# A change to a kernel

A Trainium2 kernel in raw Bass. Each change is traced through the code before it is run; then its result is given, and at the end why.

## The inputs

The reference program's inputs, by name, type and shape:

~~~text
x: float32 [3125, 256]
src: int32 [50000]
dst: int32 [50000]
edge_type_2: int32 [50000]
edge_weight: float32 [50000]
L0_gnn_W_src: float32 [256, 256]
L0_gnn_W_dst: float32 [256, 256]
L0_gnn_att_src: float32 [2, 8, 32]
L0_gnn_att_dst: float32 [2, 8, 32]
L0_gnn_bias: float32 [256]
L0_gnn_ln1_g: float32 [256]
L0_gnn_ln1_b: float32 [256]
L0_gnn_ln2_g: float32 [256]
L0_gnn_ln2_b: float32 [256]
L0_gnn_ffn_W1: float32 [1024, 256]
L0_gnn_ffn_b1: float32 [1024]
L0_gnn_ffn_W2: float32 [256, 1024]
L0_gnn_ffn_b2: float32 [256]
L0_ffn_gate_w: float32 [256, 16]
L0_ffn_gate_b: float32 [16]
L0_ffn_w1: float32 [16, 256, 512]
L0_ffn_b1: float32 [16, 512]
L0_ffn_w2: float32 [16, 512, 256]
L0_ffn_b2: float32 [16, 256]
L0_ffn_gamma: float32 [256]
L0_ffn_beta: float32 [256]
~~~

## The kernel

This version passes the check below. Parts that the changes do not touch are left out, as marked.

~~~python
import concourse.bass as bass
from concourse import mybir
from contextlib import ExitStack
P = 128
N_NODES = 3125
BLOCKS = -(-N_NODES // P)
ROWS = BLOCKS * P
N_EDGES = 50000
EDGE_TILES = -(-N_EDGES // P)
D = 256
KD = D // P
H, C = 8, 32
# ... lines 13 to 15 left out
EXPERTS, FE = 16, 512
KE = FE // P
EPS = 1e-5
LOT = 8
LOTS = 4
STEP = LOTS * LOT
CHUNKS = P // H
PER_CHUNK = -(-(EDGE_TILES + BLOCKS) // CHUNKS)
SLOTS = CHUNKS * PER_CHUNK
STEPS = SLOTS // STEP
SLOT_GROUPS = -(-SLOTS // P)
SCAN = PER_CHUNK * P
# ... lines 28 to 34 stand in the diff
bf16 = mybir.dt.bfloat16
u32 = mybir.dt.uint32
i32 = mybir.dt.int32
ALU = mybir.AluOpType
ACT = mybir.ActivationFunctionType
AX = mybir.AxisListType.X
def take(eng, sem, n=1):
    eng.wait_ge(sem, n)
    eng.sem_inc(sem, -n)
class Chain:
    def __init__(self, eng, sem):
        self.eng, self.sem, self.n = eng, sem, 0
    def __call__(self, ins):
        ins.then_inc(self.sem, 1)
        self.n += 1
        self.eng.wait_ge(self.sem, self.n)
    def also(self, ins):
        ins.then_inc(self.sem, 1)
        self.n += 1
    def close(self):
        self.eng.wait_ge(self.sem, self.n)
        self.eng.sem_inc(self.sem, -self.n)
        self.n = 0
def numbers(nc, eng, row, most):
    _, got = nc.values_load_multi_w_load_instructions(
        row, engines=[eng.engine], min_val=0, max_val=most,
        skip_runtime_bounds_check_because="the numbers are clamped on the chip when they are made")
    return got
def build(nc, a, out, scratch, stages=9):
    ctx = ExitStack()
    with ctx:
        def sem(name):
            return ctx.enter_context(nc.semaphore(name))
        def sb(name, shape, dt=fp32):
            return ctx.enter_context(nc.sbuf_tensor(name, shape, dt))
        banks = [ctx.enter_context(nc.psum_tensor(f"bank{i}", [P, 512], fp32)) for i in range(8)]
        ident = sb("ident", [P, P])
        ones = sb("ones", [P, P])
        before = sb("before", [P, P])
        lane = sb("lane", [P, P])
        part = sb("part", [P, 1])
        heads = sb("heads", [P, KD, H])
        arena = sb("arena", [P, 44000])
        def at(off, *dims, dt=fp32):
            n = 1
            for d in dims:
                n *= d
            assert off + n <= 44000, (off, n)
            v = arena[:, off:off + n]
            if dt != fp32:
                v = v.bitcast(dt)
            if len(dims) == 2:
                v = v.rearrange("p (a b) -> p a b", b=dims[1])
            elif len(dims) == 3:
                v = v.rearrange("p (a b c) -> p a b c", b=dims[1], c=dims[2])
            return v
# ... lines 91 to 93 left out
        dve_step = sem("dve_step")
# ... lines 95 to 97 left out
        PW = D + 4 * H
# ... lines 99 to 106 left out
        stats = at(o, BLOCKS, 6); o += BLOCKS * 6
        mean = at(o, BLOCKS); o += BLOCKS
        rstd = at(o, BLOCKS); o += BLOCKS
        tmp1 = at(o, BLOCKS); o += BLOCKS
# ... lines 111 to 130 left out
        def stats_to_scales(v, link, st, mn, rs, t, n_out):
            link(v.tensor_tensor(mn, st[:, :, 1], st[:, :, 4], ALU.add))
            link(v.tensor_tensor(t, st[:, :, 1], st[:, :, 4], ALU.subtract))
            link(v.tensor_scalar(mn, mn, 0.5, None, ALU.mult))
            link(v.tensor_tensor(t, t, t, ALU.mult))
            link(v.tensor_tensor(rs, st[:, :, 2], st[:, :, 5], ALU.add))
            link(v.tensor_scalar(rs, rs, 1.0 / D, EPS, ALU.mult, ALU.add))
            return v.scalar_tensor_tensor(out=rs, in0=t, scalar=0.25, in1=rs, op0=ALU.mult, op1=ALU.add)
        with nc.Block() as block:
            @block.sync
            def _(sp):
# ... lines 142 to 147 left out
                sp.dma_start(scratch["xs"].rearrange("(t p) d -> p t d", p=P), xs).then_inc(s_store, 16)
                sp.dma_start(scratch["xln"].rearrange("(t p) d -> p t d", p=P), xb).then_inc(s_store, 16)
                sp.dma_start(scratch["s"].rearrange("(t p) d -> p t d", p=P), sd[:, :, 0:2 * H]).then_inc(s_store, 16)
                sp.wait_ge(s_store, 48)
            @block.gpsimd
            def _(g):
# ... lines 154 to 162 left out
                link.also(g.affine_select(out=ident[:, :], in_=ident[:, :], compare_op=ALU.not_equal, fill=1.0,
                                          base=0, pattern=[[-1, P]], channel_multiplier=1))
                link.also(g.affine_select(out=before[:, :], in_=before[:, :], compare_op=ALU.is_gt, fill=0.0,
                                          base=0, pattern=[[1, P]], channel_multiplier=-1))
                link(g.affine_select(out=heads[:, :, :], in_=heads[:, :, :], compare_op=ALU.is_ge, fill=0.0,
                                     base=0, pattern=[[P, KD], [-C, H]], channel_multiplier=1))
                link(g.affine_select(out=heads[:, :, :], in_=heads[:, :, :], compare_op=ALU.is_ge, fill=0.0,
                                     base=C - 1, pattern=[[-P, KD], [C, H]], channel_multiplier=-1))
                link.close()
                g.sem_inc(s_const, 1)
            @block.vector
            def _(v):
# ... lines 175 to 181 left out
                v.sem_inc(s_attm, 1)
# ... lines 183 to 185 left out
                v.wait_ge(dve_step, link.n)
                stats_to_scales(v, link, stats, mean, rstd, tmp1, 1).then_inc(s_var, 1)
                v.wait_ge(s_v, 1)
                v.tensor_copy(wv[:, :, D:], banks[7][:, 0:KD * 4 * H].rearrange("p (k n) -> p k n", k=KD)).then_inc(s_vc, 1)
# ... lines 190 to 192 left out
                v.sem_inc(s_xlfree, GROUP)
                with v.Fori(0, BLOCKS // GROUP) as g:
                    for j in range(GROUP):
                        b = bass.ds(g * GROUP + j, 1)
                        take(v, s_xlfree)
                        v.tensor_scalar(xl[:, j, :], xb[:, b, :], mean[:, b], rstd[:, b],
                                        ALU.subtract, ALU.mult).then_inc(s_xl, 1)
# ... lines 200 to 208 left out
                v.sem_inc(s_tab, 1)
            @block.scalar
            def _(s):
                s.wait_ge(s_var, 1)
                s.activation(rstd, rstd, ACT.Sqrt).then_inc(s_std, 1)
                def turned_copy(j):
                    take(s, s_tr)
                    s.activation(xt[:, j, :, :], turn_slot(j), ACT.Copy).then_inc(s_xt, 1)
                def projected_copy(g, j):
                    take(s, s_pj)
                    s.activation(proj[:, bass.ds(g * GROUP + j, 1), :], banks[3 + j][:, 0:PW], ACT.Copy).then_inc(s_pjfree, 1)
# ... lines 220 to 226 left out
                s.sem_inc(s_projd, 1)
            @block.tensor
            def _(pe):
                pe.wait_ge(s_attm, 1)
                for m in range(KD):
                    for w, (wt, c0) in enumerate(((wsrc, 0), (wdst, T))):
                        for k in range(KD):
                            last = pe.matmul(banks[7][:, m * 4 * H + w * 2 * H: m * 4 * H + (w + 1) * 2 * H],
# ... lines 235 to 239 left out
                def turn(j):
                    take(pe, s_xl)
                    for k in range(KD):
                        last = pe.transpose(turn_slot(j)[:, k, :], xl[:, j, k * P:(k + 1) * P], ident[:, :])
                    last.then_inc(s_tr, 1)
                def project(j):
# ... lines 246 to 248 left out
                    for k in range(KD):
                        last = pe.matmul(banks[3 + j][:, 0:PW], xt[:, j, k, :], wv[:, k, :], start=(k == 0), stop=(k == KD - 1))
# ... lines 251 to 442 left out
                def turned_copy(h):
                    for q in range(2):
                        take(s, s_hott)
                        s.activation(hotT[:, h % 2, q * 512:(q + 1) * 512], banks[2 * (h % 2) + q][:, :], ACT.Copy).then_inc(s_hotc, 1)
# ... lines 447 to 455 left out
                def turn(h):
                    take(pe, s_hot)
                    for q in range(2):
                        for j in range(4):
                            last = pe.transpose(banks[2 * (h % 2) + q][:, j * P:(j + 1) * P],
                                                hot[:, h % 2, (4 * q + j) * P:(4 * q + j + 1) * P], ident[:, :])
                        last.then_inc(s_hott, 1)
# ... lines 463 to 505 left out
        with nc.Block() as block:
# ... lines 507 to 587 left out
            def _(pe):
                with pe.Fori(0, PER_CHUNK // 2) as i:
                    for u in range(2):
                        take(pe, s_pack)
                        for w in range(2):
                            last = pe.transpose(banks[u][:, w * P:(w + 1) * P], pack[:, u, w, :], ident[:, :])
# ... lines 594 to 617 left out
        with nc.Block() as block:
# ... lines 619 to 641 left out
            def _(v):
# ... lines 643 to 647 left out
                def weigh(i, h):
# ... lines 649 to 652 left out
                    rows = xg[:, h * LOT:(h + 1) * LOT, 0:D].rearrange("p s (h c) -> p s h c", c=C)
# ... lines 654 to 659 left out
                def add(h, blocks):
                    for j in range(LOT):
# ... lines 662 to 667 left out
                        if j % HB == HB - 1:
                            v.wait_ge(dve_step, link.n)
                            v.sem_inc(s_partfree, 1)
# ... lines 671 to 696 left out
        x1 = at(2 * BLOCKS * D, BLOCKS, D)
        x0 = at(3 * BLOCKS * D, BLOCKS, D)
        o = 4 * BLOCKS * D
        stats = at(o, BLOCKS, 6); o += BLOCKS * 6
        mean = at(o, BLOCKS); o += BLOCKS
        rstd = at(o, BLOCKS); o += BLOCKS
        tmp1 = at(o, BLOCKS); o += BLOCKS
# ... lines 704 to 734 left out
        def spread(vec):
            return vec.unsqueeze(1).to_broadcast([P, BLOCKS, D])
        def all_stats(v, link, rows):
            for b in range(BLOCKS):
                link.also(v.bn_stats(stats[:, b, :], rows[:, b, :]))
            v.wait_ge(dve_step, link.n)
            return stats_to_scales(v, link, stats, mean, rstd, tmp1, 1)
        half = GT // 2
        with nc.Block() as block:
            @block.sync
            def _(sp):
                sp.dma_start(h1, scratch["xs"].rearrange("(t p) d -> p t d", p=P)).then_inc(s_nin, 16)
                sp.dma_start(xln, scratch["xln"].rearrange("(t p) d -> p t d", p=P)).then_inc(s_nin, 16)
# ... lines 748 to 751 left out
                sp.dma_start(scratch["x1"].rearrange("(t p) d -> p t d", p=P), x1).then_inc(s_x1st, 16)
                sp.wait_ge(s_xn, 1)
                sp.dma_start(scratch["xn"].rearrange("(t p) d -> p t d", p=P), h1).then_inc(s_x1st, 16)
                sp.wait_ge(s_x1st, 32)
            @block.scalar
            def _(s):
                for n in range(6):
                    s.dma_start(vecs[:, n, :], a["vecs"][n:n + 1, :].to_broadcast([P, D])).then_inc(s_fw, 16)
                s.dma_start(fb1, a["ffn_b1"]).then_inc(s_fw, 16)
                s.wait_ge(s_var1, 1)
                s.activation(rstd, rstd, ACT.Sqrt).then_inc(s_std1, 1)
                s.wait_ge(s_fw, 16 * 9)
                with s.Fori(0, BLOCKS // GROUP) as i:
                    for q in range(3):
                        take(s, s_ft)
                        n = min(4, KD * GROUP - 4 * q)
                        s.activation(fturn[:, 4 * q:4 * q + n, :], banks[q][:, 0:n * P].rearrange("p (n e) -> p n e", e=P),
                                     ACT.Copy).then_inc(s_ftc, 1)
                    for f in range(KF):
                        for u in range(2):
                            take(s, s_up)
                            s.activation(fmid[:, f, u * half:(u + 1) * half], banks[3 + u][:, 0:half], ACT.Gelu,
                                         bias=fb1[:, f:f + 1]).then_inc(s_gelu, 1)
                s.wait_ge(s_var2, 1)
                s.activation(rstd, rstd, ACT.Sqrt).then_inc(s_std2, 1)
                s.wait_ge(s_var3, 1)
                s.activation(rstd, rstd, ACT.Sqrt).then_inc(s_std3, 1)
            @block.vector
            def _(v):
# ... lines 781 to 803 left out
                v.sem_inc(s_downfree, 2)
                with v.Fori(0, BLOCKS // GROUP) as i:
# ... lines 806 to 808 left out
                    v.wait_ge(dve_step, link.n)
                    link(v.tensor_tensor(hs, hs, vecs[:, 1, :].unsqueeze(1).to_broadcast([P, GROUP, D]), ALU.mult))
                    link(v.tensor_tensor(hs, hs, vecs[:, 2, :].unsqueeze(1).to_broadcast([P, GROUP, D]), ALU.add))
                    v.sem_inc(s_hs, 1)
                    for j in range(GROUP):
                        take(v, s_down)
                        link(v.tensor_tensor(x1[:, bass.ds(i * GROUP + j, 1), :], banks[5 + j % 2][:, 0:D], hs[:, j, :], ALU.add))
                        v.sem_inc(s_downfree, 1)
                    link.close()
                link(v.tensor_tensor(x1, x1, spread(vecs[:, 5, :]), ALU.add))
                all_stats(v, link, x1).then_inc(s_var2, 1)
                v.wait_ge(s_std2, 1)
                link(v.reciprocal(rstd, rstd))
                for b in range(BLOCKS):
                    link.also(v.tensor_scalar(x1[:, b, :], x1[:, b, :], mean[:, b:b + 1], rstd[:, b:b + 1], ALU.subtract, ALU.mult))
                v.wait_ge(dve_step, link.n)
                link(v.tensor_tensor(x1, x1, spread(vecs[:, 3, :]), ALU.mult))
                link(v.tensor_tensor(x1, x1, spread(vecs[:, 4, :]), ALU.add))
                link(v.tensor_tensor(x1, x1, x0, ALU.add))
                v.sem_inc(s_x1, 1)
                all_stats(v, link, x1).then_inc(s_var3, 1)
                v.wait_ge(s_std3, 1)
                link(v.reciprocal(rstd, rstd))
                for b in range(BLOCKS):
                    link.also(v.tensor_scalar(h1[:, b, :], x1[:, b, :], mean[:, b:b + 1], rstd[:, b:b + 1], ALU.subtract, ALU.mult))
                link.close()
                v.sem_inc(s_xn, 1)
            @block.tensor
            def _(pe):
                pe.wait_ge(s_fw, 16 * 9)
                with pe.Fori(0, BLOCKS // GROUP) as i:
                    take(pe, s_hs)
                    for n in range(KD * GROUP):
                        k, j = divmod(n, GROUP)
                        last = pe.transpose(banks[n // 4][:, n % 4 * P:(n % 4 + 1) * P], hs[:, j, k * P:(k + 1) * P], ident[:, :])
                        if n % 4 == 3 or n == KD * GROUP - 1:
                            last.then_inc(s_ft, 1)
                    take(pe, s_ftc, 3)
                    turned_in = fturn.rearrange("p (k j) e -> p k (j e)", k=KD)
                    for f in range(KF):
                        for u in range(2):
                            if f >= 1:
                                take(pe, s_gelu)
                            for k in range(KD):
                                last = pe.matmul(banks[3 + u][:, 0:half], fw1[:, k, f * P:(f + 1) * P],
                                                 turned_in[:, k, u * half:(u + 1) * half], start=(k == 0), stop=(k == KD - 1))
                            last.then_inc(s_up, 1)
                    take(pe, s_gelu, 2)
                    for j in range(GROUP):
                        take(pe, s_downfree)
                        for f in range(KF):
                            last = pe.matmul(banks[5 + j % 2][:, 0:D], fmid[:, f, j * P:(j + 1) * P], fw2[:, f, :],
                                             start=(f == 0), stop=(f == KF - 1))
                        last.then_inc(s_down, 1)
        if stages == 6:
            return
        xn = at(0, BLOCKS, D)
# ... lines 866 to 899 stand in the diff
        s_e2 = sem("second_difference_ready")
        s_e2x = sem("second_exponential_ready")
        s_chosen = sem("choices_ready")
# ... lines 903 to 923 stand in the diff
                g.wait_ge(s_scat, 16 * ASSIGN)
# ... lines 925 to 937 stand in the diff
                for b in range(BLOCKS):
                    link.also(v.max_index(topi[:, b, :], top[:, b, :], logits[:, b, :]))
                link(v.tensor_tensor(mixw[:, 1, :], top[:, :, 1], top[:, :, 0], ALU.subtract))
                v.sem_inc(s_e2, 1)
                link.also(v.tensor_copy(topf[:, 0, :], topi[:, :, 0]))
                link(v.tensor_copy(topf[:, 1, :], topi[:, :, 1]))
# ... lines 944 to 962 stand in the diff
                link(v.tensor_copy(ntile, ntile_i))
# ... lines 964 to 1003 stand in the diff
                    part_of = chosen[:, u * hw:(u + 1) * hw, :].rearrange("p j e -> p (j e)")
                    pe.matmul(banks[2 + u][:, 0:hw * EXPERTS], before[:, :], part_of, start=True, stop=True)
                    last = pe.matmul(banks[4 + u][:, 0:hw * EXPERTS], ones[:, :], part_of, start=True, stop=True)
# ... lines 1007 to 1026 stand in the diff
        s_eh = sem("expert_hidden_ready")
        s_er = sem("expert_hidden_clipped")
# ... lines 1029 to 1108 stand in the diff
                        last.then_inc(s_ey, 1)
        if stages == 8:
            return
        ya = at(0, BLOCKS, D)
# ... lines 1113 to 1174 stand in the diff
    import concourse.bacc as bacc
    from concourse import mybir
    from concourse.bass_utils import run_bass_kernel_spmd as run
    g = {k: np.asarray(v) for k, v in inputs.items()}
    tiles = lambda v, fill: np.pad(v, (0, EDGE_TILES * P - N_EDGES), constant_values=fill).reshape(EDGE_TILES, P)
    arrays = {
        "x": np.pad(g["x"], ((0, ROWS - N_NODES), (0, 0))),
        "W_srcT": g["L0_gnn_W_src"].T, "W_src": g["L0_gnn_W_src"], "W_dst": g["L0_gnn_W_dst"],
        "att": np.concatenate([g["L0_gnn_att_src"].reshape(T, D), g["L0_gnn_att_dst"].reshape(T, D)]).T,
        "src": tiles(g["src"], 0), "dst": tiles(g["dst"], 4095),
        "kind": tiles(g["edge_type_2"], 0), "weight": tiles(g["edge_weight"], 0),
    }
    arrays.update({
# ... lines 1188 to 1194 stand in the diff
    nc = bacc.Bacc("TRN2", target_bir_lowering=False, num_devices=1)
    a = {k: nc.dram_tensor("in_" + k, v.shape, mybir.dt.from_np(v.dtype), kind="ExternalInput").ap() for k, v in arrays.items()}
    f32 = mybir.dt.float32
# ... lines 1198 to 1204 stand in the diff
    return r.results[0]["out"]
~~~

## The check

Each version is built for the chip and then run in the instruction-level simulator with its race detector on. The run must end, and the outputs must be finite and agree with the reference within bounds. A version can fail by a data race, a semaphore race, a deadlock, NaN or inf, wrong values, a read of memory that it has not written, or a refusal by the build. The simulator fills memory that was never written with NaN and refuses most reads of bytes that still belong to an earlier tile.

## Change 1, to the kernel above

~~~diff
--- before.py
+++ after.py
@@ -28,7 +28,11 @@
 NEG = -3.0e38
 SUMS = D + 2 * H + 1
 ASSIGN = 2 * BLOCKS
-TILES = (2 * ROWS + EXPERTS * (P - 1)) // P
+TURN = 6
+TILES = -(-((2 * ROWS + EXPERTS * (P - 1)) // P) // TURN) * TURN
+TILES_AHEAD = TILES + 2
+PARTS = 3
+QUAD = 32
 GROUP = 5
 GT = GROUP * P
 fp32 = mybir.dt.float32
@@ -866,34 +870,38 @@
         o = BLOCKS * D
         gw = at(o, KD, EXPERTS); o += KD * EXPERTS
         gb = at(o, EXPERTS); o += EXPERTS
-        gx = at(o, 2, D); o += 2 * D
-        gt = at(o, 2, KD, P); o += 2 * KD * P
+        cmp = at(o, TILES_AHEAD, EXPERTS); o += TILES_AHEAD * EXPERTS
         logits = at(o, BLOCKS, EXPERTS); o += BLOCKS * EXPERTS
         top = at(o, BLOCKS, 8); o += BLOCKS * 8
         topi = at(o, BLOCKS, 8, dt=u32); o += BLOCKS * 8
         topf = at(o, 2, BLOCKS); o += 2 * BLOCKS
         chosen = at(o, ASSIGN, EXPERTS); o += ASSIGN * EXPERTS
-        rank = at(o, ASSIGN, EXPERTS); o += ASSIGN * EXPERTS
-        total = at(o, ASSIGN, EXPERTS); o += ASSIGN * EXPERTS
         upto = at(o, ASSIGN, EXPERTS); o += ASSIGN * EXPERTS
         ntile = at(o, EXPERTS); o += EXPERTS
         ntile_i = at(o, EXPERTS, dt=i32); o += EXPERTS
         cum = at(o, EXPERTS); o += EXPERTS
         base = at(o, EXPERTS); o += EXPERTS
-        tileno = at(o, TILES); o += TILES
-        cmp = at(o, TILES, EXPERTS); o += TILES * EXPERTS
-        tile_exp = at(o, TILES); o += TILES
+        tileno = at(o, TILES_AHEAD); o += TILES_AHEAD
+        tile_exp = at(o, TILES_AHEAD); o += TILES_AHEAD
         posf = at(o, ASSIGN); o += ASSIGN
-        zeros = at(o, GROUP, D); o += GROUP * D
+        zeros = at(o, D); o += D
+        inpart = at(o, 1); o += 1
+        gxr = at(BLOCKS * D + KD * EXPERTS + EXPERTS, 2, D)
+        gtr = at(BLOCKS * D + KD * EXPERTS + EXPERTS + 2 * D, 2, KD, P)
+        ew_at = 44000 - EXPERTS * (KD * FE + KE * D)
+        assert o <= ew_at
+        ew1 = at(ew_at, EXPERTS, KD * FE)
+        ew2 = at(ew_at + EXPERTS * KD * FE, EXPERTS, KE * D)
         mixw = sb("mixw", [P, 2, BLOCKS])
         pos = sb("pos", [P, ASSIGN], u32)
-        texp = sb("texp", [P, TILES], i32)
-        pick = sb("pick", [EXPERTS, TILES])
+        texp = sb("texp", [P, TILES_AHEAD], i32)
+        pick = sb("pick", [PARTS * QUAD, TILES_AHEAD], bf16)
         s_gw = sem("gate_weights_loaded")
         s_zero = sem("zeros_made")
         s_zst = sem("expert_rows_cleared")
         s_tile = sem("tile_numbers_ready")
         s_gx = sem("gate_block_ready")
+        s_gxfree = sem("gate_block_used")
         s_gt = sem("gate_block_turned")
         s_gtc = sem("gate_turned_copied")
         s_lg = sem("logits_ready")
@@ -903,21 +911,30 @@
         s_ranks = sem("ranks_ready")
         s_pos = sem("rows_assigned")
         s_scat = sem("rows_scattered")
+        s_ew = sem("expert_weights_loaded")
+        s_gates = sem("gate_steps_done")
+        CLEAR = 4
+        def gate_turn(j):
+            return banks[6 + j % 2][:, 0:D].rearrange("p (k n) -> p k n", k=KD)
         with nc.Block() as block:
             @block.sync
             def _(sp):
                 sp.dma_start(gw, a["gate_w"].rearrange("(k p) n -> p k n", p=P)).then_inc(s_gw, 16)
                 sp.dma_start(gb, a["gate_b"].to_broadcast([P, EXPERTS])).then_inc(s_gw, 16)
                 sp.wait_ge(s_zero, 1)
-                for n in range(TILES // GROUP):
-                    sp.dma_start(scratch["xe"][n * GT:(n + 1) * GT, :].rearrange("(t p) d -> p t d", p=P), zeros).then_inc(s_zst, 16)
+                for n in range(TILES_AHEAD // CLEAR):
+                    sp.dma_start(scratch["xe"][n * CLEAR * P:(n + 1) * CLEAR * P, :].rearrange("(t p) d -> p t d", p=P),
+                                 zeros.unsqueeze(1).to_broadcast([P, CLEAR, D])).then_inc(s_zst, 16)
+                for e in range(EXPERTS):
+                    sp.dma_start(ew1[:, e, :].rearrange("p (k f) -> p k f", k=KD), a["ew1"][e].rearrange("(k p) f -> p k f", p=P)).then_inc(s_ew, 16)
+                    sp.dma_start(ew2[:, e, :].rearrange("p (k f) -> p k f", k=KE), a["ew2"][e].rearrange("(k p) f -> p k f", p=P)).then_inc(s_ew, 16)
             @block.gpsimd
             def _(g):
                 g.memset(zeros, 0.0).then_inc(s_zero, 1)
-                g.iota(tileno, pattern=[[1, TILES]], base=0, channel_multiplier=0,
+                g.iota(tileno, pattern=[[1, TILES_AHEAD]], base=0, channel_multiplier=0,
                        allow_small_or_imprecise_dtypes=True).then_inc(s_tile, 1)
+                g.wait_ge(s_zst, 16 * (TILES_AHEAD // CLEAR))
                 g.wait_ge(s_pos, 1)
-                g.wait_ge(s_zst, 16 * (TILES // GROUP))
                 for j in range(ASSIGN):
                     g.indirect_dma_start(out=scratch["xe"], out_offset=bass.IndirectOffsetOnAxis(ap=pos[:, j:j + 1], axis=0),
                                          in_=xn[:, j % BLOCKS, :], in_offset=None).then_inc(s_scat, 16)
@@ -925,13 +942,15 @@
             @block.vector
             def _(v):
                 link = Chain(v, dve_step)
+                v.sem_inc(s_gxfree, 2)
                 v.wait_ge(s_gw, 32)
-                with v.Fori(0, BLOCKS) as i:
-                    b = bass.ds(i, 1)
-                    v.tensor_copy(gx[:, 0, :], xn[:, b, :]).then_inc(s_gx, 1)
-                    take(v, s_lg)
-                    link(v.tensor_tensor(logits[:, b, :], banks[1][:, 0:EXPERTS], gb, ALU.add))
-                    link.close()
+                with v.Fori(0, BLOCKS // GROUP) as i:
+                    for j in range(GROUP):
+                        take(v, s_gxfree)
+                        v.tensor_copy(gxr[:, j % 2, :], xn[:, bass.ds(i * GROUP + j, 1), :]).then_inc(s_gx, 1)
+                v.wait_ge(s_lg, 1)
+                link(v.tensor_tensor(logits, banks[1][:, 0:BLOCKS * EXPERTS].rearrange("p (b e) -> p b e", e=EXPERTS),
+                                     gb.unsqueeze(1).to_broadcast([P, BLOCKS, EXPERTS]), ALU.add))
                 for b in range(BLOCKS):
                     link.also(v.max(top[:, b, :], logits[:, b, :]))
                 v.wait_ge(dve_step, link.n)
@@ -944,19 +963,21 @@
                 link(v.tensor_tensor(chosen, lane[:, 0:EXPERTS].unsqueeze(1).to_broadcast([P, ASSIGN, EXPERTS]),
                                      topf.rearrange("p k b -> p (k b)").unsqueeze(2).to_broadcast([P, ASSIGN, EXPERTS]), ALU.is_equal))
                 v.sem_inc(s_chosen, 1)
+                link(v.memset(cmp, 1.0))
                 v.wait_ge(s_e2x, 1)
                 link(v.tensor_scalar(mixw[:, 0, :], mixw[:, 1, :], 1.0, None, ALU.add))
                 link(v.reciprocal(mixw[:, 0, :], mixw[:, 0, :]))
-                link(v.tensor_tensor(mixw[:, 1, :], mixw[:, 1, :], mixw[:, 0, :], ALU.mult))
+                link.also(v.tensor_tensor(mixw[:, 1, :], mixw[:, 1, :], mixw[:, 0, :], ALU.mult))
                 v.wait_ge(s_ranks, 1)
                 hw = ASSIGN // 2
-                for u in range(2):
-                    link.also(v.tensor_copy(rank[:, u * hw:(u + 1) * hw, :], banks[2 + u][:, 0:hw * EXPERTS].rearrange("p (j e) -> p j e", e=EXPERTS)))
-                    link.also(v.tensor_copy(total[:, u * hw:(u + 1) * hw, :], banks[4 + u][:, 0:hw * EXPERTS].rearrange("p (j e) -> p j e", e=EXPERTS)))
-                link.also(v.memset(cmp, 1.0))
+                def in_psum(n, u):
+                    return banks[n + u][:, 0:hw * EXPERTS].rearrange("p (j e) -> p j e", e=EXPERTS)
+                for e in range(EXPERTS):
+                    link.also(v.tensor_tensor_scan(upto[:, 0:hw, e], cmp[:, 0:hw, 0], in_psum(4, 0)[:, :, e], 0.0, ALU.mult, ALU.add))
                 v.wait_ge(dve_step, link.n)
                 for e in range(EXPERTS):
-                    link.also(v.tensor_tensor_scan(upto[:, :, e], cmp[:, 0:ASSIGN, 0], total[:, :, e], 0.0, ALU.mult, ALU.add))
+                    link.also(v.tensor_tensor_scan(upto[:, hw:, e], cmp[:, 0:hw, 0], in_psum(4, 1)[:, :, e],
+                                                   upto[:, hw - 1, e:e + 1], ALU.mult, ALU.add))
                 v.wait_ge(dve_step, link.n)
                 link(v.tensor_scalar(ntile_i, upto[:, ASSIGN - 1, :], float(P - 1), None, ALU.add))
                 link(v.tensor_single_scalar(ntile_i, ntile_i, 7, ALU.arith_shift_right))
@@ -964,40 +985,59 @@
                 link(v.tensor_tensor_scan(cum, cmp[:, 0, :], ntile, 0.0, ALU.mult, ALU.add))
                 link(v.tensor_tensor(base, cum, ntile, ALU.subtract))
                 link(v.tensor_scalar(base, base, float(P), None, ALU.mult))
-                link(v.tensor_tensor(upto, upto, total, ALU.subtract))
-                link(v.tensor_tensor(rank, rank, upto, ALU.add))
-                link(v.tensor_tensor(rank, rank, base.unsqueeze(1).to_broadcast([P, ASSIGN, EXPERTS]), ALU.add))
-                link(v.tensor_tensor(rank, rank, chosen, ALU.mult))
-                link(v.tensor_reduce(posf, rank, AX, ALU.add))
+                for n, op in ((4, ALU.subtract), (2, ALU.add)):
+                    for u in range(2):
+                        cols = upto[:, u * hw:(u + 1) * hw, :]
+                        link(v.tensor_tensor(cols, cols, in_psum(n, u), op))
+                link(v.tensor_tensor(upto, upto, base.unsqueeze(1).to_broadcast([P, ASSIGN, EXPERTS]), ALU.add))
+                link(v.tensor_tensor(upto, upto, chosen, ALU.mult))
+                link(v.tensor_reduce(posf, upto, AX, ALU.add))
                 link(v.tensor_copy(pos[:, :], posf))
                 v.sem_inc(s_pos, 1)
                 v.wait_ge(s_tile, 1)
-                link(v.tensor_tensor(cmp, cum.unsqueeze(1).to_broadcast([P, TILES, EXPERTS]),
-                                     tileno.unsqueeze(2).to_broadcast([P, TILES, EXPERTS]), ALU.is_le))
+                link(v.tensor_tensor(cmp, cum.unsqueeze(1).to_broadcast([P, TILES_AHEAD, EXPERTS]),
+                                     tileno.unsqueeze(2).to_broadcast([P, TILES_AHEAD, EXPERTS]), ALU.is_le))
                 link(v.tensor_reduce(tile_exp, cmp, AX, ALU.add))
                 link(v.tensor_scalar(tile_exp, tile_exp, float(EXPERTS - 1), None, ALU.min))
                 link.also(v.tensor_copy(texp[:, :], tile_exp))
-                link(v.tensor_scalar(pick[:, :], tile_exp[0:EXPERTS], part[0:EXPERTS, :], None, ALU.is_equal))
+                link(v.tensor_copy(inpart, part[:, :]))
+                for n in range(1, PARTS):
+                    rows = inpart[n * QUAD:(n + 1) * QUAD]
+                    link.also(v.tensor_scalar(rows, rows, -float(n * QUAD), None, ALU.add))
+                v.wait_ge(dve_step, link.n)
+                link(v.tensor_scalar(pick[:, :], tile_exp[0:PARTS * QUAD], inpart[0:PARTS * QUAD], None, ALU.is_equal))
                 link.close()
             @block.scalar
             def _(s):
-                with s.Fori(0, BLOCKS) as i:
-                    take(s, s_gt)
-                    s.activation(gt[:, 0, :, :], banks[0][:, 0:D].rearrange("p (k n) -> p k n", k=KD), ACT.Copy).then_inc(s_gtc, 1)
+                with s.Fori(0, BLOCKS // GROUP) as i:
+                    for j in range(GROUP):
+                        take(s, s_gt)
+                        s.activation(gtr[:, j % 2, :, :], gate_turn(j), ACT.Copy).then_inc(s_gtc, 1)
                 s.wait_ge(s_e2, 1)
                 s.activation(mixw[:, 1, :], mixw[:, 1, :], ACT.Exp).then_inc(s_e2x, 1)
             @block.tensor
             def _(pe):
                 pe.wait_ge(s_gw, 32)
-                with pe.Fori(0, BLOCKS) as i:
+                def turn(j):
                     take(pe, s_gx)
                     for k in range(KD):
-                        last = pe.transpose(banks[0][:, k * P:(k + 1) * P], gx[:, 0, k * P:(k + 1) * P], ident[:, :])
+                        last = pe.transpose(gate_turn(j)[:, k, :], gxr[:, j % 2, k * P:(k + 1) * P], ident[:, :])
                     last.then_inc(s_gt, 1)
+                def gate(i, j):
                     take(pe, s_gtc)
+                    pe.sem_inc(s_gxfree, 1)
                     for k in range(KD):
-                        last = pe.matmul(banks[1][:, 0:EXPERTS], gt[:, 0, k, :], gw[:, k, :], start=(k == 0), stop=(k == KD - 1))
-                    last.then_inc(s_lg, 1)
+                        last = pe.matmul(banks[1][:, bass.ds((i * GROUP + j) * EXPERTS, EXPERTS)], gtr[:, j % 2, k, :], gw[:, k, :],
+                                         start=(k == 0), stop=(k == KD - 1))
+                    return last
+                with pe.Fori(0, BLOCKS // GROUP) as i:
+                    turn(0)
+                    for j in range(1, GROUP):
+                        turn(j)
+                        gate(i, j - 1)
+                    gate(i, GROUP - 1).then_inc(s_gates, 1)
+                pe.wait_ge(s_gates, BLOCKS // GROUP)
+                pe.sem_inc(s_lg, 1)
                 pe.wait_ge(s_chosen, 1)
                 hw = ASSIGN // 2
                 for u in range(2):
@@ -1007,20 +1047,24 @@
                 last.then_inc(s_ranks, 1)
         if stages == 7:
             return
+        NB = FE + D
         o = 0
-        ew1 = at(o, EXPERTS, KD * FE); o += EXPERTS * KD * FE
-        ew2 = at(o, EXPERTS, KE * D); o += EXPERTS * KE * D
-        ein = at(o, GROUP, D); o += GROUP * D
+        ein = at(o, TURN, D); o += TURN * D
         eturn = at(o, 2, KD, P); o += 2 * KD * P
         ehid = at(o, 2, FE); o += 2 * FE
         ehturn = at(o, 2, KE, P); o += 2 * KE * P
-        eout = at(o, GROUP, D); o += GROUP * D
-        epick = at(o, 2, P)[0:EXPERTS]; o += 2 * P
-        eb1 = at(o, FE)[0:EXPERTS]; o += FE
-        eb2 = at(o, D)[0:EXPERTS]; o += D
-        s_ew = sem("expert_weights_loaded")
-        s_ein = [sem(f"expert_tile_loaded{j}") for j in range(GROUP)]
-        s_einfree = [sem(f"expert_tile_used{j}") for j in range(GROUP)]
+        eout = at(o, TURN, D); o += TURN * D
+        biases = at(o, NB)[0:PARTS * QUAD]; o += NB
+        left = at(o, NB)[0:PARTS * QUAD]; o += NB
+        bpart = at(o, NB // 2, dt=bf16)[0:PARTS * QUAD]; o += NB // 2
+        bparts = at(o, NB // 2, dt=bf16)[0:PARTS * QUAD]; o += NB // 2
+        epick = at(o, P, dt=bf16)[0:PARTS * QUAD].rearrange("p (u n) -> p u n", u=2); o += P
+        assert o <= ew_at
+        s_bclear = sem("bias_rows_cleared")
+        s_bias = sem("biases_loaded")
+        s_bparts = sem("bias_parts_ready")
+        s_ein = [sem(f"expert_tile_loaded{j}") for j in range(TURN)]
+        s_einfree = [sem(f"expert_tile_used{j}") for j in range(TURN)]
         s_epick = sem("expert_picked")
         s_et = sem("expert_tile_turned")
         s_etc = sem("expert_turned_copied")
@@ -1029,80 +1073,112 @@
         s_eht = sem("expert_hidden_turned")
         s_ehc = sem("expert_hidden_copied")
         s_ey = sem("expert_product_ready")
-        s_eyc = [sem(f"expert_output_ready{j}") for j in range(GROUP)]
-        s_eys = [sem(f"expert_output_stored{j}") for j in range(GROUP)]
-        s_eofree = [sem(f"expert_output_free{j}") for j in range(GROUP)]
-        EX = TILES // GROUP
+        s_eyc = [sem(f"expert_output_ready{j}") for j in range(TURN)]
+        s_eys = [sem(f"expert_output_stored{j}") for j in range(TURN)]
+        s_eofree = [sem(f"expert_output_free{j}") for j in range(TURN)]
+        TURNS = TILES // TURN
         xe_t = scratch["xe"].rearrange("(t p) d -> p t d", p=P)
         ye_t = scratch["ye"].rearrange("(t p) d -> p t d", p=P)
         with nc.Block() as block:
             @block.sync
             def _(sp):
-                sp.dma_start(eb1, a["eb1"]).then_inc(s_ew, 16)
-                sp.dma_start(eb2, a["eb2"]).then_inc(s_ew, 16)
-                for e in range(EXPERTS):
-                    sp.dma_start(ew1[:, e, :].rearrange("p (k f) -> p k f", k=KD), a["ew1"][e].rearrange("(k p) f -> p k f", p=P)).then_inc(s_ew, 16)
-                    sp.dma_start(ew2[:, e, :].rearrange("p (k f) -> p k f", k=KE), a["ew2"][e].rearrange("(k p) f -> p k f", p=P)).then_inc(s_ew, 16)
-                with sp.Fori(0, EX) as i:
-                    for j in range(GROUP):
-                        take(sp, s_einfree[j])
-                        sp.dma_start(ein[:, j, :], xe_t[:, bass.ds(i * GROUP + j, 1), :]).then_inc(s_ein[j], 16)
+                for j in range(2):
+                    sp.dma_start(ein[:, j, :], xe_t[:, j, :]).then_inc(s_ein[j], 16)
+                sp.wait_ge(s_bclear, 1)
+                for n in range(PARTS):
+                    sp.dma_start(biases[n * QUAD:n * QUAD + EXPERTS, :], a["ebias"]).then_inc(s_bias, 16)
+                with sp.Fori(0, TURNS) as i:
+                    for j in range(2, TURN + 2):
+                        take(sp, s_einfree[j % TURN])
+                        sp.dma_start(ein[:, j % TURN, :], xe_t[:, bass.ds(i * TURN + j, 1), :]).then_inc(s_ein[j % TURN], 16)
             @block.gpsimd
             def _(g):
-                with g.Fori(0, EX) as i:
-                    for j in range(GROUP):
+                with g.Fori(0, TURNS) as i:
+                    for j in range(TURN):
                         take(g, s_eyc[j])
-                        g.dma_start(ye_t[:, bass.ds(i * GROUP + j, 1), :], eout[:, j, :]).then_inc(s_eys[j], 16)
-                    for j in range(GROUP):
+                        g.dma_start(ye_t[:, bass.ds(i * TURN + j, 1), :], eout[:, j, :]).then_inc(s_eys[j], 16)
+                    for j in range(TURN):
                         g.wait_ge(s_eys[j], 16 * (i + 1))
                         g.sem_inc(s_eofree[j], 1)
             @block.vector
             def _(v):
-                for j in range(GROUP):
+                for j in range(TURN):
+                    v.sem_inc(s_eofree[j], 1)
+                for j in range(2, TURN):
                     v.sem_inc(s_einfree[j], 1)
-                    v.sem_inc(s_eofree[j], 1)
-                with v.Fori(0, EX) as i:
-                    for j in range(GROUP):
-                        v.tensor_copy(epick[:, j % 2, :], pick[:, bass.ds(i * GROUP + j, 1)].to_broadcast([EXPERTS, P])).then_inc(s_epick, 1)
+                v.memset(biases, 0.0).then_inc(s_bclear, 1)
+                v.wait_ge(s_bias, 16 * PARTS)
+                link = Chain(v, dve_step)
+                link(v.tensor_copy(bpart, biases))
+                link.also(v.tensor_copy(bparts[0:QUAD], bpart[0:QUAD]))
+                link(v.tensor_tensor(left, biases, bpart, ALU.subtract))
+                link(v.tensor_copy(bpart, left))
+                link.also(v.tensor_copy(bparts[QUAD:2 * QUAD], bpart[QUAD:2 * QUAD]))
+                link(v.tensor_tensor(left, left, bpart, ALU.subtract))
+                link(v.tensor_copy(bparts[2 * QUAD:], left[2 * QUAD:]))
+                link.close()
+                v.sem_inc(s_bparts, 1)
+                def picked(i, j):
+                    v.tensor_copy(epick[:, j % 2, :], pick[:, bass.ds(i * TURN + j, 1)].to_broadcast([PARTS * QUAD, P])).then_inc(s_epick, 1)
+                picked(0, 0)
+                with v.Fori(0, TURNS) as i:
+                    for j in range(TURN):
+                        picked(i, j + 1)
                         take(v, s_eht)
                         v.tensor_copy(ehturn[:, j % 2, :, :].rearrange("p k n -> p (k n)"), banks[4 + j % 2][:, :]).then_inc(s_ehc, 1)
+                        take(v, s_eofree[j])
                         take(v, s_ey)
-                        take(v, s_eofree[j])
-                        v.sem_inc(s_einfree[j], 1)
                         v.tensor_copy(eout[:, j, :], banks[6 + j % 2][:, 0:D]).then_inc(s_eyc[j], 1)
             @block.scalar
             def _(s):
-                with s.Fori(0, EX) as i:
-                    for j in range(GROUP):
-                        take(s, s_et)
-                        s.activation(eturn[:, j % 2, :, :].rearrange("p k n -> p (k n)"), banks[j % 2][:, 0:D], ACT.Copy).then_inc(s_etc, 1)
-                        take(s, s_eh)
-                        s.activation(ehid[:, j % 2, :], banks[2 + j % 2][:, :], ACT.Relu).then_inc(s_er, 1)
+                def turned_copy(j):
+                    take(s, s_et)
+                    s.activation(eturn[:, j % 2, :, :].rearrange("p k n -> p (k n)"), banks[j % 2][:, 0:D], ACT.Copy).then_inc(s_etc, 1)
+                def clip(j):
+                    take(s, s_eh)
+                    s.activation(ehid[:, j % 2, :], banks[2 + j % 2][:, :], ACT.Relu).then_inc(s_er, 1)
+                turned_copy(0)
+                turned_copy(1)
+                clip(0)
+                with s.Fori(0, TURNS) as i:
+                    for j in range(TURN):
+                        turned_copy(j)
+                        clip(j + 1)
             @block.tensor
             def _(pe):
-                pe.wait_ge(s_ew, 16 * (2 + 2 * EXPERTS))
-                with pe.Fori(0, EX) as i:
-                    for j in range(GROUP):
-                        pe.wait_ge(s_ein[j], 16 * (i + 1))
-                        for k in range(KD):
-                            last = pe.transpose(banks[j % 2][:, k * P:(k + 1) * P], ein[:, j, k * P:(k + 1) * P], ident[:, :])
-                        last.then_inc(s_et, 1)
-                        e, = numbers(nc, pe, texp[0:1, bass.ds(i * GROUP + j, 1)], EXPERTS - 1)
-                        take(pe, s_epick)
-                        take(pe, s_etc)
-                        hid = banks[2 + j % 2][:, :]
-                        pe.matmul(hid, epick[:, j % 2, :], eb1, start=True, stop=False)
-                        for k in range(KD):
-                            last = pe.matmul(hid, eturn[:, j % 2, k, :], ew1[:, bass.ds(e, 1), k * FE:(k + 1) * FE],
-                                             start=False, stop=(k == KD - 1))
-                        last.then_inc(s_eh, 1)
+                def turn_in(loads, j):
+                    pe.wait_ge(s_ein[j % TURN], 16 * loads)
+                    for k in range(KD):
+                        last = pe.transpose(banks[j % 2][:, k * P:(k + 1) * P], ein[:, j % TURN, k * P:(k + 1) * P], ident[:, :])
+                    last.then_inc(s_et, 1)
+                def first_product(i, j):
+                    e, = numbers(nc, pe, texp[0:1, bass.ds(i * TURN + j, 1)], EXPERTS - 1)
+                    take(pe, s_epick)
+                    take(pe, s_etc)
+                    pe.sem_inc(s_einfree[j % TURN], 1)
+                    hid = banks[2 + j % 2][:, :]
+                    pe.matmul(hid, epick[:, j % 2, :], bparts[:, 0:FE], start=True, stop=False)
+                    for k in range(KD):
+                        last = pe.matmul(hid, eturn[:, j % 2, k, :], ew1[:, bass.ds(e, 1), k * FE:(k + 1) * FE],
+                                         start=False, stop=(k == KD - 1))
+                    last.then_inc(s_eh, 1)
+                pe.wait_ge(s_ew, 16 * 2 * EXPERTS)
+                pe.wait_ge(s_bparts, 1)
+                turn_in(1, 0)
+                turn_in(1, 1)
+                first_product(0, 0)
+                with pe.Fori(0, TURNS) as i:
+                    for j in range(TURN):
                         take(pe, s_er)
                         for k in range(KE):
                             last = pe.transpose(banks[4 + j % 2][:, k * P:(k + 1) * P], ehid[:, j % 2, k * P:(k + 1) * P], ident[:, :])
                         last.then_inc(s_eht, 1)
+                        turn_in(i + 1 + (j + 2) // TURN, j + 2)
+                        first_product(i, j + 1)
+                        e, = numbers(nc, pe, texp[0:1, bass.ds(i * TURN + j, 1)], EXPERTS - 1)
+                        prod = banks[6 + j % 2][:, 0:D]
+                        pe.matmul(prod, epick[:, j % 2, :], bparts[:, FE:NB], start=True, stop=False)
                         take(pe, s_ehc)
-                        prod = banks[6 + j % 2][:, 0:D]
-                        pe.matmul(prod, epick[:, j % 2, :], eb2, start=True, stop=False)
                         for k in range(KE):
                             last = pe.matmul(prod, ehturn[:, j % 2, k, :], ew2[:, bass.ds(e, 1), k * D:(k + 1) * D],
                                              start=False, stop=(k == KE - 1))
@@ -1113,62 +1189,86 @@
         yb = at(BLOCKS * D, BLOCKS, D)
         x1 = at(2 * BLOCKS * D, BLOCKS, D)
         xn = at(3 * BLOCKS * D, BLOCKS, D)
-        o = 4 * BLOCKS * D
+        yn = at(4 * BLOCKS * D, BLOCKS, D)
+        o = 5 * BLOCKS * D
         stats = at(o, BLOCKS, 6); o += BLOCKS * 6
         mean = at(o, BLOCKS); o += BLOCKS
         rstd = at(o, BLOCKS); o += BLOCKS
         tmp1 = at(o, BLOCKS); o += BLOCKS
         evec = at(o, 2, D); o += 2 * D
         s_c9 = sem("combine_inputs_loaded")
-        s_y = sem("expert_rows_gathered")
+        s_y = [sem(f"expert_rows_gathered{g}") for g in range(BLOCKS // GROUP)]
         s_var9 = sem("ln4_variances_ready")
         s_std9 = sem("ln4_deviations_ready")
+        s_sh9 = sem("ln4_shifts_ready")
+        s_nr9 = sem("ln4_normalised")
         s_fin = sem("result_ready")
         s_out = sem("result_stored")
         whole = N_NODES // P
         with nc.Block() as block:
             @block.sync
             def _(sp):
+                sp.dma_start(xn, scratch["xn"].rearrange("(t p) d -> p t d", p=P)).then_inc(s_c9, 16)
                 sp.dma_start(x1, scratch["x1"].rearrange("(t p) d -> p t d", p=P)).then_inc(s_c9, 16)
-                sp.dma_start(xn, scratch["xn"].rearrange("(t p) d -> p t d", p=P)).then_inc(s_c9, 16)
                 for n in range(2):
                     sp.dma_start(evec[:, n, :], a["evecs"][n:n + 1, :].to_broadcast([P, D])).then_inc(s_c9, 16)
-                sp.wait_ge(s_fin, 1)
-                sp.dma_start(out[0:whole * P, :].rearrange("(t p) d -> p t d", p=P), ya[:, 0:whole, :]).then_inc(s_out, 16)
-                sp.dma_start(out[whole * P:, :], ya[0:N_NODES - whole * P, whole, :]).then_inc(s_out, 16)
-                sp.wait_ge(s_out, 32)
+                for g in range(BLOCKS // GROUP):
+                    first, last = g * GROUP, min((g + 1) * GROUP, whole)
+                    sp.wait_ge(s_fin, g + 1)
+                    sp.dma_start(out[first * P:last * P, :].rearrange("(t p) d -> p t d", p=P), yn[:, first:last, :]).then_inc(s_out, 16)
+                sp.dma_start(out[whole * P:, :], yn[0:N_NODES - whole * P, whole, :]).then_inc(s_out, 16)
+                sp.wait_ge(s_out, 16 * (BLOCKS // GROUP + 1))
             @block.gpsimd
             def _(g):
-                for j in range(ASSIGN):
-                    g.indirect_dma_start(out=(ya, yb)[j // BLOCKS][:, j % BLOCKS, :], out_offset=None, in_=scratch["ye"],
-                                         in_offset=bass.IndirectOffsetOnAxis(ap=pos[:, j:j + 1], axis=0)).then_inc(s_y, 16)
+                for b in range(BLOCKS):
+                    for n, rows in enumerate((ya, yb)):
+                        g.indirect_dma_start(out=rows[:, b, :], out_offset=None, in_=scratch["ye"],
+                                             in_offset=bass.IndirectOffsetOnAxis(ap=pos[:, n * BLOCKS + b:n * BLOCKS + b + 1], axis=0)
+                                             ).then_inc(s_y[b // GROUP], 16)
             @block.vector
             def _(v):
                 link = Chain(v, dve_step)
                 v.wait_ge(s_c9, 64)
-                v.wait_ge(s_y, 16 * ASSIGN)
-                link.also(v.tensor_tensor(ya, ya, mixw[:, 0, :].unsqueeze(2).to_broadcast([P, BLOCKS, D]), ALU.mult))
-                link(v.tensor_tensor(yb, yb, mixw[:, 1, :].unsqueeze(2).to_broadcast([P, BLOCKS, D]), ALU.mult))
-                link(v.tensor_tensor(ya, ya, yb, ALU.add))
-                link(v.tensor_tensor(ya, ya, xn, ALU.add))
-                for b in range(BLOCKS):
-                    link.also(v.bn_stats(stats[:, b, :], ya[:, b, :]))
-                v.wait_ge(dve_step, link.n)
-                stats_to_scales(v, link, stats, mean, rstd, tmp1, 1).then_inc(s_var9, 1)
-                v.wait_ge(s_std9, 1)
-                link(v.reciprocal(rstd, rstd))
-                for b in range(BLOCKS):
-                    link.also(v.tensor_scalar(ya[:, b, :], ya[:, b, :], mean[:, b:b + 1], rstd[:, b:b + 1], ALU.subtract, ALU.mult))
-                v.wait_ge(dve_step, link.n)
-                link(v.tensor_tensor(ya, ya, spread(evec[:, 0, :]), ALU.mult))
-                link(v.tensor_tensor(ya, ya, spread(evec[:, 1, :]), ALU.add))
-                link(v.tensor_tensor(ya, ya, x1, ALU.add))
-                link.close()
-                v.sem_inc(s_fin, 1)
+                link(v.tensor_tensor(x1, x1, spread(evec[:, 1, :]), ALU.add))
+                def finish(g):
+                    rows = slice(g * GROUP, (g + 1) * GROUP)
+                    v.wait_ge(s_nr9, GROUP * (g + 1))
+                    link(v.tensor_tensor(yn[:, rows, :], yn[:, rows, :], evec[:, 0, :].unsqueeze(1).to_broadcast([P, GROUP, D]), ALU.mult))
+                    link(v.tensor_tensor(yn[:, rows, :], yn[:, rows, :], x1[:, rows, :], ALU.add))
+                    v.sem_inc(s_fin, 1)
+                for g in range(BLOCKS // GROUP):
+                    rows = slice(g * GROUP, (g + 1) * GROUP)
+                    v.wait_ge(s_y[g], 16 * 2 * GROUP)
+                    for b in range(g * GROUP, (g + 1) * GROUP):
+                        link.also(v.scalar_tensor_tensor(out=ya[:, b, :], in0=ya[:, b, :], scalar=mixw[:, 0, b:b + 1], in1=xn[:, b, :],
+                                                         op0=ALU.mult, op1=ALU.add))
+                    for n, b in enumerate(range(g * GROUP, (g + 1) * GROUP)):
+                        v.wait_ge(dve_step, link.n - GROUP + 1)
+                        link.also(v.scalar_tensor_tensor(out=ya[:, b, :], in0=yb[:, b, :], scalar=mixw[:, 1, b:b + 1], in1=ya[:, b, :],
+                                                         op0=ALU.mult, op1=ALU.add))
+                    for n, b in enumerate(range(g * GROUP, (g + 1) * GROUP)):
+                        v.wait_ge(dve_step, link.n - GROUP + 1)
+                        link.also(v.bn_stats(stats[:, b, :], ya[:, b, :]))
+                    v.wait_ge(dve_step, link.n)
+                    stats_to_scales(v, link, stats[:, rows, :], mean[:, rows], rstd[:, rows], tmp1[:, rows], 1).then_inc(s_var9, 1)
+                    if g:
+                        finish(g - 1)
+                    v.wait_ge(s_std9, g + 1)
+                    link(v.reciprocal(rstd[:, rows], rstd[:, rows]))
+                    link(v.scalar_tensor_tensor(out=mean[:, rows], in0=mean[:, rows], scalar=-1.0, in1=rstd[:, rows],
+                                                op0=ALU.mult, op1=ALU.mult))
+                    v.sem_inc(s_sh9, 1)
+                finish(BLOCKS // GROUP - 1)
+                link.close()
             @block.scalar
             def _(s):
-                s.wait_ge(s_var9, 1)
-                s.activation(rstd, rstd, ACT.Sqrt).then_inc(s_std9, 1)
+                for g in range(BLOCKS // GROUP):
+                    rows = slice(g * GROUP, (g + 1) * GROUP)
+                    s.wait_ge(s_var9, g + 1)
+                    s.activation(rstd[:, rows], rstd[:, rows], ACT.Sqrt).then_inc(s_std9, 1)
+                    s.wait_ge(s_sh9, g + 1)
+                    for b in range(g * GROUP, (g + 1) * GROUP):
+                        s.activation(yn[:, b, :], ya[:, b, :], ACT.Identity, bias=mean[:, b:b + 1], scale=rstd[:, b:b + 1]).then_inc(s_nr9, 1)
 _IN = ["x", "W_srcT", "W_src", "W_dst", "att", "src", "dst", "kind", "weight"]
 def kernel(**inputs):
     import numpy as np
@@ -1188,7 +1288,7 @@
         "vecs": np.stack([g["L0_gnn_" + k] for k in ("bias", "ln1_g", "ln1_b", "ln2_g", "ln2_b", "ffn_b2")]),
         "ffn_W1T": g["L0_gnn_ffn_W1"].T, "ffn_W2T": g["L0_gnn_ffn_W2"].T, "ffn_b1": g["L0_gnn_ffn_b1"].reshape(KF, P).T,
         "gate_w": g["L0_ffn_gate_w"], "gate_b": g["L0_ffn_gate_b"].reshape(1, EXPERTS),
-        "ew1": g["L0_ffn_w1"], "eb1": g["L0_ffn_b1"], "ew2": g["L0_ffn_w2"], "eb2": g["L0_ffn_b2"],
+        "ew1": g["L0_ffn_w1"], "ew2": g["L0_ffn_w2"], "ebias": np.concatenate([g["L0_ffn_b1"], g["L0_ffn_b2"]], 1),
         "evecs": np.stack([g["L0_ffn_gamma"], g["L0_ffn_beta"]]),
     })
     arrays = {k: np.ascontiguousarray(v) for k, v in arrays.items()}
@@ -1198,7 +1298,7 @@
     KIND = "Internal"
     scratch = {k: nc.dram_tensor(k + "_t", s, f32, kind=KIND).ap() for k, s in
                {"xs": (ROWS, D), "xln": (ROWS, D), "s": (ROWS, 2 * H), "ends": (P, 4), "ends2": (P, 2),
-                "x1": (ROWS, D), "xn": (ROWS, D), "xe": (TILES * P, D), "ye": (TILES * P, D)}.items()}
+                "x1": (ROWS, D), "xn": (ROWS, D), "xe": (TILES_AHEAD * P, D), "ye": (TILES * P, D)}.items()}
     out = nc.dram_tensor("out", (N_NODES, D), f32, kind="ExternalOutput").ap()
     build(nc, a, out, scratch, 9)
     r = run(nc, [{"in_" + k: v for k, v in arrays.items()}], core_ids=[0])
~~~

### Trace

1. The diff, hunk by hunk.
 - Constants: `TURN`=6, `TILES` goes from 65 to 66, `TILES_AHEAD`=68, `PARTS`=3, `QUAD`=32.
 - Routing arena: `rank`/`total` go; `gxr`, `gtr` overlay `cmp`; `ew1`, `ew2` sit at the arena's top; `pick` becomes [96,68] bf16.
 - New semaphores: `s_gxfree`, `s_gates`, `s_ew` moved earlier. Gate turns use banks 6 and 7, logits bank 1.
 - sync/gpsimd: `xe` is cleared four tiles at a time and expert weights load early.
 - vector/scalar/tensor in routing: gate loop in groups of 5 over two slots; scans read PSUM; `inpart` is added.
 - Experts: biases split in three bf16 parts, pipelined loop of 6, a tile read ahead.
 - Combine: by group, with `yn`, `s_sh9`, `s_nr9`. Host: `ebias`, longer `xe`.

2. Space. BLOCKS=25, KD=2, KE=4. Routing offsets: 6400, `gw` 6432, `gb` 6448, `cmp` 7536, `logits` 7936, `top`/`topi` 8336, `topf` 8386, `chosen` 9186, `upto` 9986, four 16s 10050, `tileno`/`tile_exp` 10186, `posf` 10236, `zeros` 10492, `inpart` 10493. `ew_at` = 44000 - 16*2048 = 11232. The assert holds. `gxr` is 6448..6960 and `gtr` 6960..7472, both inside `cmp` only. The expert stage ends at 8064, below 11232. Combine starts its small arrays at 32000. Space closes.

3. Clearing: 68/4 = 17 DMAs, and `g.wait_ge(s_zst, 16 * (TILES_AHEAD // CLEAR))` waits for 272. The zero-step broadcast is on the source, and the Trainium skill says a DMA source may repeat. Closed.

4. Gate loop: who frees a `gxr` slot? Vector starts with 2 tokens and does `take(v, s_gxfree)` before `v.tensor_copy(gxr[:, j % 2, :], ...)`. Tensor returns one with `take(pe, s_gtc)` then `pe.sem_inc(s_gxfree, 1)` in `gate`. Block n therefore needs n+1 tokens, so gates 0..n-2 have returned theirs.
 - Block 2 (j=2, slot 0) needs gate 0's token. Gate 0 took block 0's `s_gtc`, so block 0's turn was complete. Slot 0 is free.
 - Block 4 (j=4, slot 0) needs gates 0..2. Block 2's turn is complete.
 - Block 5 is i=1, j=0, and `j % 2` is 0 again, because GROUP is 5. The preceding user of slot 0 is block 4, not block 3. Block 5 needs gates 0..3 only.

5. Does gate 3's token imply that block 4's transposes have finished? Tensor order at j=4 is `turn(j)` then `gate(i, j - 1)`. Block 4's transposes are issued, then `take(pe, s_gtc)` waits for scalar's copy of block 3, which depends on block 3's turn only. Then `pe.sem_inc(s_gxfree, 1)` has no instruction attached. The Trainium skill (PSUM page) says a sequencer-only instruction waits only for dispatch of the prior ones, and an increment there is no completion signal. Block 4's completion is seen through `s_gt`, scalar's copy and gate 4's `take(pe, s_gtc)`, whose token comes later and is not needed by block 5. So vector's write of `gxr` slot 0 for block 5 has no order after tensor's read of the same 1 KiB per partition for block 4.

6. Could some other edge supply the order? Vector waits on nothing but `s_gxfree` in this loop. `s_gx` runs from vector to tensor; it orders block 4's write before its read, not the read before block 5's write. `s_lg` is awaited after the loop. None closes it. The same holds for blocks 9/10, 14/15 and 19/20.

7. The other rings at that boundary. Bank 6 of block 5: `turn(0)` follows gate 4's take of block 4's copy, so it is free. `gtr` slot 0: scalar writes block 5 after `s_gt` from block 5's turn, issued after gate 4's matmuls; the Trainium skill says matmuls complete in program order, so it is free. Only `gxr` is exposed.

8. Logits: 25*16 = 400 columns fit bank 1. Each block's start clears written-bits, but the earlier groups are finished and their data stay. `pe.wait_ge(s_gates, BLOCKS // GROUP)` needs all 5 attached increments before `s_lg`; that also frees `gxr`/`gtr` before `v.memset(cmp, 1.0)`.

9. Scans: each instruction has one PSUM tensor input. The first half is waited for before `upto[:, hw - 1, e:e + 1]` seeds the second half. Then banks 4,5 are subtracted and 2,3 added, as before. `inpart` subtracts 32 and 64 at partitions 32 and 64, so `pick` matches experts in three quadrants; lanes 16..31 of each never match.

10. Bias parts: memset, then `s_bclear`, three loads, 48 awaited. Rows 0..31 hold the bf16 head, 32..63 the second residual, 64..95 the third. All 96 rows of `bparts` are written before `s_bparts`. Values close.

11. Expert loop. Tiles 0 and 1 are preloaded; `einfree` 2..5 start at 1. i=0, j=6 loads tile 6 into slot 0 after `first_product(0,0)`. Tensor at j=4 waits for 16*(i+2) on slot 0: preload plus i+1 loads agree. Last trip, i=10: tiles 66 and 67 exist in `xe`, and `first_product` reads `texp` up to 66. Counts: 68 turns and 68 turned copies, 67 first products and picks, 66 second products and `s_eht`. No wait is short. TURN is even, so parity survives the back edge, unlike in step 4. `epick` slot reuse follows `take(v, s_ey)` of the tile two before; `ehid` and `eturn` follow tensor order.

12. Combine: `s_y[g]` reaches 160 from ten gathers each. The staggered waits `link.n - GROUP + 1` give exactly the matching block. Shift is -mean*rstd, before `s_sh9`. `finish` waits for 5(g+1) normalised blocks. Stores cover 24 blocks plus 53 rows. Closed.

13. Weighing: counts, space and values close, and no deadlock appears. The unclosed place is `gxr` slot 0 at each group boundary, a write-after-read between vector and tensor that a happens-before detector reports. In time the transposes will usually be over, so values would likely survive; only a detector going by timing alone would miss it. The forecast is a data race at block 5.

Verdict before the run: it fails with a data race (chance of passing: 24 in 100).

### Result

The version failed with a data race.

~~~text
RaceCondition: Single-core race (core 0)
WRITE(arena) without proper synchronization with prior op READ(arena) which is PE instruction #1893, but this WRITE is only synchronized with PE instructions through #1890.
Prior Instruction I-3834 :  PE Matmult out=[dt.float32@bank6_set:[[512, 128], [1, 128]]] in=[dt.float32@ident_set:[[128, 128], [1, 128]], dt.float32@arena_set+6448:[[44000, 128], [1, 128]]] start_tensor_calc=True stop_tensor_calc=True is_transpose=True tile_size=(128, 128) tile_position=(0, 0) 
Current Instruction I-3536 : DVE TensorCopy out=[dt.float32@arena_set+6448:[[44000, 128], [1, 256]]] in=[dt.float32@arena_set:R[DVE_tmp_3543][[44000, 128], [1, 256]]]  update:S[gate_block_ready]++1
~~~

## Trying a fix

Step 5 found this fault. The WRITE is vector's copy of block 5 into `gxr` slot 0 at arena 6448; the READ, PE #1893, is a block 4 transpose into bank 6. The tokens reach only #1890. A repair can make vector see gate 4's token before the next group restarts at slot 0.

~~~diff
--- before.py
+++ after.py
@@ -949,4 +949,5 @@
                         take(v, s_gxfree)
                         v.tensor_copy(gxr[:, j % 2, :], xn[:, bass.ds(i * GROUP + j, 1), :]).then_inc(s_gx, 1)
+                    v.wait_ge(s_gxfree, 2)
                 v.wait_ge(s_lg, 1)
                 link(v.tensor_tensor(logits, banks[1][:, 0:BLOCKS * EXPERTS].rearrange("p (b e) -> p b e", e=EXPERTS),
~~~

Each group begins with two tokens and takes five, so `s_gxfree` is back at 2 only after gates 0 to 4 returned theirs, and gate 4's follows scalar's copy of block 4. Both slots are then free. Those gates need nothing from the next group, so no deadlock arises, and no count or space changes. The remaining risk is a fault later in the pipelined expert or combine stage that the early stop hid; their orders recount cleanly. Chance of passing: 83 in 100.

The patched version passed the check.

The run confirms that `v.wait_ge(s_gxfree, 2)` clears the race in the simulator; the patched version was not run on a chip. It cures the fault: gate 4's token is the first one that shows block 4's transposes complete. That token also waits for scalar's copy of block 4 out of bank 6, which `gxr` slot 0 itself does not need. What goes is the overlap of block 5's copy with block 4's transposes and with that copy. On the last trip the wait repeats what `v.wait_ge(s_lg, 1)` already gives. The message names no blocks, so 4 and 5 are inferred from the code.

## Why change 1 failed

The deciding rule comes from the message and a skill page: the Trainium skill (PSUM page) says a sequencer-only increment waits only for the dispatch of earlier instructions, so such a freeing token covers only the completions that tensor had waited for, by a wait or an explicit drain, before it. In the original, one `gx` slot was safe because `take(v, s_lg)` followed every copy. A chip is exposed too: block 4's transpose could read block 5's rows. Not run there.

The trace in hindsight. Steps 4 to 6 decided it, and they hold on a recount, with the later pairs 9/10, 14/15 and 19/20.

Step 10 is false in "32..63 the second residual": those rows hold the bf16 of the first residual, `biases` minus its bf16 head; the second residual is in rows 64 to 95. The conclusion on values is untouched.

The offsets of step 2 and the counts of steps 3, 11 and 12 recompute as written. The patched version's pass supports the closures in steps 8 to 12 in the simulator only. No second fault showed.

To carry over. When a ring is indexed by the position in an unrolled loop body, as with `j % 2`, and the number of slots does not divide the length of the body, the order of slots breaks at the back edge: check the slot reuse there. Check everywhere that the freeing token follows the completion of the last reader of that slot, or of something ordered after it, not only its issue.
